# A change to a kernel

A Trainium2 kernel in raw Bass. Each change is traced through the code before it is run; then its result is given, and at the end why.

## The inputs

From the reference program:

~~~python
kernel_name = 'mk_macaron_d1_jaxref_r8_b701f2'
~~~

The reference program's inputs, by name, type and shape:

~~~text
L0_attn_x: float32 [16, 256, 128]
L0_attn_Wq: float32 [128, 512]
L0_attn_Wkv: float32 [128, 128]
L0_attn_Wo: float32 [512, 128]
L0_attn_norm_w: float32 [128]
L0_attn_norm_b: float32 [128]
L0_attn_out_norm_w: float32 [128]
L0_attn_out_norm_b: float32 [128]
L0_ffn_norm1_w: float32 [128]
L0_ffn_norm2_w: float32 [128]
L0_ffn_Wq: float32 [128, 128]
L0_ffn_Wdkv: float32 [64, 128]
L0_ffn_Wuk: float32 [128, 64]
L0_ffn_Wuv: float32 [128, 64]
L0_ffn_Wo: float32 [128, 128]
L0_ffn_ln_g: float32 [64]
L0_ffn_ln_b: float32 [64]
L0_ffn_gate_w: float32 [4, 128]
L0_ffn_gate_b: float32 [4]
L0_ffn_W1: float32 [4, 512, 128]
L0_ffn_b1: float32 [4, 512]
L0_ffn_W2: float32 [4, 128, 512]
L0_ffn_b2: float32 [4, 128]
~~~

## The kernel

This version passes the check below. Parts that the changes do not touch are left out, as marked.

~~~python
from contextlib import ExitStack
import concourse.bass as bass
import numpy as np
from concourse import mybir
F32 = mybir.dt.float32
F32R = mybir.dt.float32r
BF16 = mybir.dt.bfloat16
I32 = mybir.dt.int32
U32 = mybir.dt.uint32
ALU = mybir.AluOpType
ACT = mybir.ActivationFunctionType
AX = mybir.AxisListType
P = 128
NB, SEQ, D = 16, 256, 128
NT = NB * SEQ // P
KT = SEQ // P
MH, MD = 16, 8
HH = MH // 2
LAT = 64
NE, HID = 4, 512
HC = HID // P
AH, AD = 8, 64
PAIRS = AH // 2
# ... lines 24 to 28 left out
ASCALE = float(AD) ** -0.5
def is_int(v):
    return isinstance(v, int)
def due(count):
    return max(count, 0) if is_int(count) else count
def value(eng, count):
    return due(count) if is_int(count) else eng.to_reg(count)
def cols(start, size):
    return slice(start, start + size) if is_int(start) else bass.ds(start, size)
def words(view):
# ... lines 39 to 45 stand in the diff
    pass
X_FIRST = 1
CT = 4
CN = CT * P
CHUNKS = (NB * SEQ + NE * (CN - 1)) // CN
REGION = NB * SEQ
ROW_XN, ROW_U, ROW_X, ROW_ID, ROW_W = 0, D, 2 * D, 3 * D, 3 * D + 8
ROW_BUFS, W_BUFS = 4, 3
# ... lines 54 to 64 left out
def load_inputs(sp, T, A, L):
    tokens = A["x"].rearrange("b (k p) d -> p (b k) d", p=P)
    X = T.X[:, :].rearrange("p (t d) -> p t d", d=D)
    cut = X_FIRST * KT
    sp.dma_start(X[:, 0:cut, :], tokens[:, 0:cut, :]).then_inc(L.first, 16)
    sp.dma_start(T.latent_weights[:, :], A["latent_weights"]).then_inc(L.first, 16)
    sp.dma_start(T.latent_rows[:, :], A["latent_rows"]).then_inc(L.first, 16)
    sp.dma_start(X[:, cut:NT, :], tokens[:, cut:NT, :]).then_inc(L.x, 16)
    sp.dma_start(T.weights[:, :], A["weights"]).then_inc(L.rest, 16)
    sp.dma_start(T.spread[:, :], A["spread"].to_broadcast([P, SPREAD_W])).then_inc(L.rest, 16)
def make_constants(pool, T, L):
# ... lines 76 to 99 left out
    pool.affine_select(out=T.neg[:, :, :], in_=T.neg[:, :, :], compare_op=ALU.is_ge, fill=-BIG, base=0,
                       pattern=[[0, 4], [-1, P]], channel_multiplier=1).then_inc(T.made, 1)
def make_buffers(pool, T, L):
    for buf in range(VA_BUFS):
# ... lines 104 to 106 left out
    for buf in range(VA_BUFS):
        blocks = T.va[buf][:, :].rearrange("p (a c x) -> p a c x", c=3, x=VW)
        ins = pool.memset(blocks[:, :, 0:3:2, MD:MD + 1], 1.0)
# ... lines 110 to 120 left out
SLOTS = len(UNITS)
# ... lines 122 to 124 left out
TURN_ORDER = [turn for s in range(SLOTS) for turn in TURNS[s]]
MISC_BANKS = 3
BANK = {"out_t": 0, "max_t": 1, "wo": 2, "un_t": 0, "gate": 1, "latent": 2, "q": 0, "rank": 1, "latent_t": 2, "v": 0,
        "k": 1, "head_t": 2, "gate_t": 0}
SCORE_SLOTS = {0: (-1, 4), 1: (-1, 5), 2: (0, 0), 3: (0, 1), 4: (0, 2), 5: (0, 3)}
# ... lines 130 to 142 left out
def before(kind, b):
    bank = BANK[kind]
    line = [(k, i + off) for i in range(FIRST_STEP, LAST_STEP) for k, off in TURN_ORDER
            if BANK[k] == bank and 0 <= i + off < NB]
    at = line.index((kind, b))
    return line[at - 1] if at else None
# ... lines 149 to 156 left out
        self.turn = {k: sem(f"mla_{k}_ready") for k, _ in TURN_ORDER}
        self.taken = {k: sem(f"mla_{k}_taken") for k, _ in TURN_ORDER}
# ... lines 159 to 173 left out
        self.exp = [sem(f"mla_exp{v}") for v in range(2)]
        self.masked = [sem(f"mla_masked{g}") for g in range(2)]
        self.ov_full = [sem(f"mla_ov_full{g}") for g in range(2)]
# ... lines 177 to 182 left out
        self.xn = sem("mla_xn")
# ... lines 184 to 186 left out
        self.sorted = [sem(f"mla_sorted{n}") for n in range(2)]
def mla_phase(nc, T, S, base, L=None, A=None):
    tiles = ExitStack()
    with tiles:
        def sb(name, shape, dt=F32):
            return tiles.enter_context(nc.sbuf_tensor(f"mla{base}_{name}", shape, dt))
        def pb(name):
            return tiles.enter_context(nc.psum_tensor(f"mla{base}_{name}", [P, 512], F32))
# ... lines 195 to 212 left out
        mx = [sb(f"mx{n}", [P, KT, MH]) for n in range(2)]
        mt_hi = sb("mt_hi", [MH, SEQ], F32R)
        mt_lo = sb("mt_lo", [MH, SEQ], F32R)
        pr = sb("pr", [P, SLOTS * 2, 512])
        ot = sb("ot", [P, 2, SEQ])
        rec = sb("rec", [P, KT * MH])
# ... lines 219 to 221 left out
        rows = [sb(f"rows{n}", [P, KT, ROW_W]) for n in range(2)]
# ... lines 223 to 240 left out
        ov = pb("ov")
        banks = [pb(f"misc{n}") for n in range(MISC_BANKS)]
        misc = {kind: banks[BANK[kind]] for kind, _ in TURN_ORDER}
        block = tiles.enter_context(nc.Block(f"mla{base}"))
        X = T.X
        def queries(buf, half, used, h, first, size):
            at = h * 2 * SEQ + first
            return T.stack[buf][half * HALF:half * HALF + used, at:at + size]
        def keys(buf, half, used, h, first, size):
            at = (h * 2 + 1) * SEQ + first
# ... lines 251 to 256 left out
        def ok(b):
            return 0 <= b < NB
        def n(b):
            return max(b + base + 1, 0)
# ... lines 261 to 268 left out
        def _(sp):
# ... lines 270 to 403 left out
            def exponentials(b, v):
                for half in range(2):
                    act.wait_ge(S.st_full[half], nu(b, v))
                    act.wait_ge(S.ov_full[v // 3], n(b - 1))
                    act.activation(pr[:, 2 * v + half, :], st[half][:, :], ACT.Exp, scale=MSCALE)\
                        .then_inc(S.exp[half], 1)
# ... lines 410 to 498 left out
            def row_stats(b):
                if L and b == 0:
                    dve.wait_ge(L.first, 3 * 16)
                if L and b == X_FIRST:
                    dve.wait_ge(L.x, 16)
                for k in range(KT):
                    ins = dve.bn_stats(st6[:, k, :], X[:, cols(b * SEQ + k * D, D)])
                ins.then_inc(S.bn, 1)
                dve.wait_ge(S.bn, n(b))
                dve.wait_ge(S.rnorm, n(b - 1))
                for k in range(KT):
                    ins = dve.bn_aggr(mv[:, k, :], st6[:, k, :])
                ins.then_inc(S.stats, 1)
# ... lines 512 to 572 left out
                dve.tensor_tensor(lg[:, :, :], misc["gate"][:, 0:KT * NE].rearrange("p (k e) -> p k e", e=NE),
                                  T.gate_b[:, :].unsqueeze(1).to_broadcast([P, KT, NE]), ALU.add)\
# ... lines 575 to 634 left out
        def _(pe):
# ... lines 636 to 747 left out
            def value_products(b, g):
                if g == 0:
                    pe.wait_ge(S.taken["v"], n(b))
                    pe.wait_ge(S.ov_taken[1], n(b - 1))
                else:
                    pe.wait_ge(S.ov_taken[0], n(b))
                pe.wait_ge(S.masked[g], n(b))
                for kt in range(KT):
                    for half in range(2):
                        for m in range(4):
                            v = 3 * g + (m // 2 if kt == 0 else 2)
                            size = SEQ - kt * P
                            at = (m % 2 if kt == 0 else m) * size
                            block_at = ((kt * HH + 4 * g + m) * 3 + half) * VW
                            ins = pe.matmul(ov[2 * VW * m:2 * VW * (m + 1), kt * P:SEQ],
                                            va[b % VA_BUFS][:, block_at:block_at + 2 * VW],
                                            pr[:, 2 * v + half, at:at + size], start=(kt == 0 and half == 0),
                                            stop=(kt == KT - 1 and half == 1), skip_group_check=True)
                ins.then_inc(S.ov_full[g], 1)
# ... lines 767 to 769 left out
            for i in steps:
                for s in range(SLOTS):
# ... lines 772 to 779 left out
                    off, v = SCORE_SLOTS[s]
# ... lines 781 to 787 left out
        self.rows = [sem(f"moe_rows{n}") for n in range(ROW_BUFS)]
        self.xt_ready = [sem(f"moe_xt_ready{n}") for n in range(2)]
        self.xt = sem("moe_xt")
# ... lines 791 to 797 left out
def moe_phase(nc, T, S, phase, dst):
    tiles = ExitStack()
    with tiles:
        def sb(name, shape, dt=F32):
            return tiles.enter_context(nc.sbuf_tensor(f"moe{phase}_{name}", shape, dt))
        def pb(name):
            return tiles.enter_context(nc.psum_tensor(f"moe{phase}_{name}", [P, 512], F32))
# ... lines 805 to 814 left out
        before = sb("before", [P, CHUNKS])
# ... lines 816 to 823 left out
        rows = [sb(f"rows{n}", [P, CT, ROW_W]) for n in range(ROW_BUFS)]
        xT = [sb(f"xT{n}", [D, CN]) for n in range(2)]
# ... lines 826 to 833 left out
        def n(c):
            return phase * CHUNKS + c + 1
# ... lines 836 to 840 left out
        def _(sp):
# ... lines 842 to 854 left out
        def _(pool):
# ... lines 856 to 867 left out
        def _(act):
            def take_input(c):
                act.wait_ge(S.xt_ready[c % 2], uses(c, 2))
                if c >= 2:
                    act.wait_ge(S.h_full[HC - 1], n(c - 2))
                act.activation(xT[c % 2][:, :], xp[c % 2][:, :], ACT.Copy, scale=T.norm2[:, 0:1]).then_inc(S.xt, 1)
# ... lines 874 to 885 left out
        def _(dve):
# ... lines 887 to 931 left out
            def finish(c):
# ... lines 933 to 939 left out
                dve.tensor_tensor(ys[:, :, :], yb[:, :, :], inputs[:, :, ROW_U:ROW_U + D], ALU.add).then_inc(S.summed, 1)
# ... lines 941 to 943 left out
                dve.scalar_tensor_tensor(o[buf][:, :, :], ys[:, :, :], 0.5, inputs[:, :, ROW_X:ROW_X + D],
                                         op0=ALU.mult, op1=ALU.add).then_inc(S.out, 1)
# ... lines 946 to 953 left out
        def _(pe):
            def turn_input(c):
                buf = c % 2
                pe.wait_ge(S.rows[c % ROW_BUFS], uses(c, ROW_BUFS) * 16)
                if c >= 2:
                    pe.wait_ge(S.xt, n(c - 2))
                for k in range(CT):
                    ins = pe.transpose(xp[buf][:, k * P:(k + 1) * P], rows[c % ROW_BUFS][:, k, ROW_XN:ROW_XN + D], T.ident[:, :])
                ins.then_inc(S.xt_ready[buf], 1)
            def block_in(c, q):
                buf = c % 2
                if q == 0:
                    pe.wait_ge(S.w[c % W_BUFS], uses(c, W_BUFS) * 16)
                    pe.wait_ge(S.xt, n(c))
# ... lines 968 to 981 left out
            for c in range(CHUNKS):
# ... lines 983 to 988 left out
                if c + 1 < CHUNKS:
                    turn_input(c + 1)
# ... lines 991 to 1003 stand in the diff
        self.stats = sem("mqa_stats")
        self.sum_eps = sem("mqa_sum_eps")
        self.load = [sem(f"mqa_load{part}") for part in range(LOADS)]
        self.veps = sem("mqa_veps")
        self.rnorm = sem("mqa_rnorm")
        self.xn = sem("mqa_xn")
        self.turn = {k: sem(f"mqa_{k}_ready") for k, _ in MISC_ORDER}
        self.taken = {k: sem(f"mqa_{k}_taken") for k, _ in MISC_ORDER}
        self.k_hi = sem("mqa_k_hi")
        self.vals = sem("mqa_vals")
# ... lines 1014 to 1028 stand in the diff
        self.o_rnorm = sem("mqa_o_rnorm")
# ... lines 1030 to 1036 stand in the diff
        def sb(name, shape, dt=F32):
            return tiles.enter_context(nc.sbuf_tensor(f"mqa_{name}", shape, dt))
        def pb(name):
            return tiles.enter_context(nc.psum_tensor(f"mqa_{name}", [P, 512], F32))
        st6 = sb("st6", [P, KT, 6])
        mv = sb("mv", [P, KT, 2])
# ... lines 1043 to 1060 stand in the diff
        oveps = sb("oveps", [P, KT])
        ors = sb("ors", [P, KT])
# ... lines 1063 to 1072 stand in the diff
        def ok(b):
# ... lines 1074 to 1094 stand in the diff
                iteration(i, i % 2)
            pairs = (NB - 2 - first) // 2
            with eng.Fori(0, pairs) as j:
                iteration(j * 2 + first, 1)
# ... lines 1099 to 1116 stand in the diff
        def _(pool):
            def row_factors(b):
                count0 = value(pool, n(b))
                count1 = value(pool, n(b - 1))
                pool.wait_ge(T.made, 1)
                pool.wait_ge(S.stats, count0)
                pool.wait_ge(S.xn, count1)
                pool.tensor_scalar(veps[:, 0, :], mv[:, :, 1], EPS5, EPS5 * EPS5, ALU.mult, ALU.add)\
                    .then_inc(S.sum_eps, 1)
                pool.wait_ge(S.sum_eps, due(n(b)))
                pool.tensor_tensor(veps[:, 1, :], veps[:, 0, :], mv[:, :, 1], ALU.add).then_inc(S.veps, 1)
                pool.wait_ge(S.veps, due(n(b)))
                pool.tensor_tensor(rs[:, :], veps[:, 1, :], T.neghalf[:, 0, 0:KT], ALU.pow).then_inc(S.rnorm, 1)
            def out_factors(b):
                count0 = value(pool, n(b))
                pool.wait_ge(T.made, 1)
                pool.wait_ge(S.o_stats, count0)
# ... lines 1134 to 1139 stand in the diff
                pool.tensor_tensor(o_w[:, :, :], o_n[:, :, :], row(T.out_w), ALU.mult).then_inc(S.o_w, 1)
                pool.wait_ge(S.o_w, due(n(b)))
# ... lines 1142 to 1230 stand in the diff
                ins.then_inc(S.bn, 1)
                count0 = value(dve, n(b))
                dve.wait_ge(T.made, 1)
                dve.wait_ge(S.bn, count0)
                for k in range(KT):
                    ins = dve.bn_aggr(mv[:, k, :], st6[:, k, :])
                ins.then_inc(S.stats, 1)
            def norm_rows(b):
                dve.wait_ge(S.rnorm, due(n(b)))
                dve.wait_ge(S.turn["xt"], due(n(b - 1)))
                for k in range(KT):
# ... lines 1242 to 1266 stand in the diff
                ins.then_inc(S.o_bn, 1)
                count0 = value(dve, n(b))
                dve.wait_ge(T.made, 1)
                dve.wait_ge(S.o_bn, count0)
                for k in range(KT):
                    ins = dve.bn_aggr(omv[:, k, :], ost6[:, k, :])
                ins.then_inc(S.o_stats, 1)
            def out_norm(b):
                dve.wait_ge(S.o_rnorm, due(n(b)))
                dve.wait_ge(S.o_w, due(n(b - 1)))
                for k in range(KT):
                    ins = dve.tensor_scalar(o_n[:, k, :], o_sb[:, k, :], omv[:, k, 0:1], ors[:, k:k + 1],
# ... lines 1279 to 1395 stand in the diff
    inv_freq = (np.float32(1.0) / np.float32(10000.0) ** (np.arange(half, dtype=np.float32) / np.float32(half)))
    angle = np.arange(SEQ, dtype=np.float32)[:, None] * inv_freq[None, :].astype(np.float32)
    cos, sin = np.cos(angle).T, np.sin(angle).T
    cos8 = np.concatenate([cos, cos])
    sin8 = np.concatenate([-sin, sin])
    rows = lambda a: np.ascontiguousarray(np.tile(np.repeat(a, HH, axis=0), (2, 1)), dtype=np.float32)
# ... lines 1402 to 1410 left out
def laid_out(v):
# ... lines 1412 to 1414 left out
    a = {
# ... lines 1416 to 1418 left out
        "wuv": np.ascontiguousarray(by_pair(v["L0_ffn_Wuv"]).T), "wo": np.ascontiguousarray(by_pair(v["L0_ffn_Wo"].T)),
# ... lines 1420 to 1426 stand in the diff
        "norm_w": col(v["L0_attn_norm_w"]), "norm_b": col(v["L0_attn_norm_b"]),
        "out_w": v["L0_attn_out_norm_w"].reshape(1, D), "out_b": v["L0_attn_out_norm_b"].reshape(1, D),
        "norm1": col(v["L0_ffn_norm1_w"]), "ln_g": col(v["L0_ffn_ln_g"]), "ln_b": col(v["L0_ffn_ln_b"]),
    }
    experts = [np.concatenate([v["L0_ffn_W1"][e].T, v["L0_ffn_W2"][e].reshape(D, HC, P).transpose(2, 1, 0).reshape(P, HID),
# ... lines 1432 to 1439 left out
def build(nc, A, out):
    ctx = ExitStack()
    with ctx:
        def sb(name, shape, dt=F32):
            return ctx.enter_context(nc.sbuf_tensor(name, shape, dt))
        def sem(name):
            return ctx.enter_context(nc.semaphore(name))
        T = Tiles()
        T.made = sem("made")
        T.X = sb("X", [P, NT * D])
        def packed(name, rows, widths):
            tile = sb(name, [rows, sum(widths.values())])
            at, views = 0, {}
# ... lines 1453 to 1456 left out
        T.latent_weights, lw = packed("latent_weights", P, LATENT_WEIGHTS)
        T.latent_rows, lr = packed("latent_rows", LAT, LATENT_ROWS)
        T.weights, w = packed("weights", P, WEIGHTS)
        T.spread, sw = packed("spread", P, SPREAD)
        T.wdkv, T.wq, T.wq_swap, T.wo = lw["wdkv"], lw["wq"], lw["wq_swap"], lw["wo"]
        T.cos, T.sin, T.norm1 = lw["cos"], lw["sin"], lw["norm1"]
        T.wuk, T.wuk_swap, T.wuv, T.ln_g, T.ln_b = lr["wuk"], lr["wuk_swap"], lr["wuv"], lr["ln_g"], lr["ln_b"]
        T.norm2, T.gate, T.gate_b = w["norm2"], w["gate"], sw["gate_b"]
        T.awq, T.awk, T.awv, T.awo = w["awq"], w["awk"], w["awv"], w["awo"]
        T.norm_w, T.norm_b, T.out_w, T.out_b = w["norm_w"], w["norm_b"], sw["out_w"], sw["out_b"]
        T.stack = [sb(f"stack{n}", [P, HH * 2 * SEQ], F32R) for n in range(STACKS)]
        T.va = [sb(f"va{n}", [P, KT * HH * 3 * VW]) for n in range(VA_BUFS)]
        T.neghalf = sb("neghalf", [P, 2, KT])
        T.powers = sb("powers", [P, 3, KT])
        T.ident, T.ident_bf = sb("ident", [P, P]), sb("ident_bf", [P, P], BF16)
        T.neg = sb("neg", [P, 4, P], BF16)
        T.before, T.ones_bf = sb("before", [P, P], BF16), sb("ones_bf", [P, P], BF16)
        T.rank, T.regions, T.base = sb("rank", [P, KT, NE]), sb("regions", [P, NE]), sb("base", [P, NE])
        T.steps = sb("steps", [P, NE, REGION // CN])
        T.chunk, T.chunk_rows = sb("chunk", [P, NE - 1, CHUNKS]), sb("chunk_rows", [P, CHUNKS])
        T.spare = sb("spare", [P, CT, ROW_W])
        T.sorted_rows = [nc.dram_tensor(f"sorted_rows{n}", (NE * REGION, ROW_W), F32, kind="Internal").ap()
                         for n in range(2)]
        T.middle = nc.dram_tensor("middle", (NB * SEQ, D), F32, kind="Internal").ap()
        T.experts = A["experts"]
# ... lines 1482 to 1499 left out
~~~

## The check

Each version is built for the chip and then run in the instruction-level simulator with its race detector on. The run must end, and the outputs must be finite and agree with the reference within bounds. A version can fail by a data race, a semaphore race, a deadlock, NaN or inf, wrong values, a read of memory that it has not written, or a refusal by the build. The simulator fills memory that was never written with NaN and refuses most reads of bytes that still belong to an earlier tile.

## Change 1, to the kernel above

~~~diff
--- before.py
+++ after.py
@@ -39,7 +39,7 @@
     return view.bitcast(F32)
 LATENT_WEIGHTS = {"wdkv": LAT, "wq": P, "wq_swap": P, "wo": D, "cos": SEQ, "sin": SEQ, "norm1": 1}
 LATENT_ROWS = {"wuk": P, "wuk_swap": P, "wuv": D, "ln_g": 1, "ln_b": 1}
-WEIGHTS = {"norm2": 1, "gate": NE, "awq": AH * P, "awk": P, "awv": AD, "awo": PAIRS * D, "norm_w": 1, "norm_b": 1}
+WEIGHTS = {"norm2": 1, "gate": NE, "awq": AH * AD, "awk": P, "awv": AD, "awo": PAIRS * D, "norm_w": 1, "norm_b": 1}
 SPREAD = {"gate_b": NE, "out_w": D, "out_b": D}
 SPREAD_W = sum(SPREAD.values())
 class Tiles:
@@ -991,13 +991,10 @@
                 block_out(c, 2)
                 block_out(c, 3)
 PR4 = 4
-PT_LAG = 2
-LOADS = 4
-LOADED_FOR = ((0,), (1, 2, 3))
-Q_SLOTS = {3: 0, 5: 1, 6: 2, 7: 3}
-PAIR_SLOTS = {4: (0, 0), 6: (0, 1), 0: (-1, 2), 2: (-1, 3)}
-MULTI_MISC = {0: ("xt", 1), 2: ("kv", 1), 4: ("wo", -1)}
-MISC_ORDER = [MULTI_MISC[s] for s in sorted(MULTI_MISC)]
+LOADS = 5
+LOAD_BATCHES = (1, 3, 4, 4, 4)
+QUERY_SLOTS = {2: (1, 0), 3: (1, 1), 0: (0, 2), 1: (0, 3)}
+MISC_ORDER = (("xt", 1), ("kv", 1), ("wo", -1))
 class MqaSems:
     def __init__(self, sem):
         self.bn = sem("mqa_bn")
@@ -1014,15 +1011,16 @@
         self.q_ready = sem("mqa_q_ready")
         self.q_hi = sem("mqa_q_hi")
         self.q = sem("mqa_q")
-        self.s_full = [sem(f"mqa_s_full{n}") for n in range(2)]
-        self.mx = [sem(f"mqa_mx{n}") for n in range(2)]
-        self.exp = [sem(f"mqa_exp{n}") for n in range(2)]
-        self.pt_full = [sem(f"mqa_pt_full{n}") for n in range(2)]
-        self.pt_sb = [sem(f"mqa_pt_sb{n}") for n in range(2)]
-        self.ov_full = [sem(f"mqa_ov_full{n}") for n in range(2)]
-        self.ov_sb = [sem(f"mqa_ov_sb{n}") for n in range(2)]
-        self.rec = [sem(f"mqa_rec{n}") for n in range(2)]
-        self.pn = [sem(f"mqa_pn{n}") for n in range(2)]
+        self.s_full = [sem(f"mqa_s_full{m}") for m in range(2)]
+        self.mx = [sem(f"mqa_mx{m}") for m in range(2)]
+        self.exp = [sem(f"mqa_exp{m}") for m in range(2)]
+        self.pt_full = [sem(f"mqa_pt_full{m}") for m in range(2)]
+        self.pt_sb = [sem(f"mqa_pt_sb{m}") for m in range(2)]
+        self.ov_full = sem("mqa_ov_full")
+        self.ov_sb = sem("mqa_ov_sb")
+        self.rec = [sem(f"mqa_rec{m}") for m in range(2)]
+        self.pn = [sem(f"mqa_pn{m}") for m in range(2)]
+        self.pn_last = sem("mqa_pn_last")
         self.o_bn = sem("mqa_o_bn")
         self.o_stats = sem("mqa_o_stats")
         self.o_veps = sem("mqa_o_veps")
@@ -1030,7 +1028,6 @@
         self.o_norm = sem("mqa_o_norm")
         self.o_w = sem("mqa_o_w")
         self.o_b = sem("mqa_o_b")
-        self.x = sem("mqa_x")
 def mqa_phase(nc, T, S):
     tiles = ExitStack()
     with tiles:
@@ -1043,18 +1040,18 @@
         veps = sb("veps", [P, 2, KT])
         rs = sb("rs", [P, KT])
         xn = sb("xn", [P, KT, D])
-        xT = sb("xT", [D, SEQ])
+        xT = [sb(f"xT{n}", [D, SEQ]) for n in range(2)]
         k_hi = [sb(f"k_hi{n}", [P, SEQ], F32R) for n in range(2)]
         k_lo = [sb(f"k_lo{n}", [P, SEQ], F32R) for n in range(2)]
         vals = [sb(f"vals{n}", [P, KT, AD]) for n in range(2)]
-        q_all = [sb(f"q_all{n}", [AD, 2 * SEQ]) for n in range(2)]
-        qst = [sb(f"qst{n}", [P, AH * SEQ], F32R) for n in range(2)]
+        q_hi = sb("q_hi", [P, PAIRS, SEQ], F32R)
+        q_lo = sb("q_lo", [P, PAIRS, SEQ], F32R)
         nmax = sb("nmax", [P, AH, KT])
         sums = sb("sums", [P, AH, KT])
         recs = sb("recs", [P, AH, KT])
         pr = sb("pr", [P, PR4, KT, SEQ])
         pt = sb("pt", [P, PR4, KT, SEQ])
-        oT = sb("oT", [P, PAIRS, SEQ])
+        oT = [sb(f"oT{n}", [P, PAIRS, SEQ]) for n in range(2)]
         o_sb = sb("o_sb", [P, KT, D])
         ost6 = sb("ost6", [P, KT, 6])
         omv = sb("omv", [P, KT, 2])
@@ -1063,10 +1060,10 @@
         o_n = sb("o_n", [P, KT, D])
         o_w = sb("o_w", [P, KT, D])
         o_b = sb("o_b", [P, KT, D])
-        sp_ = [pb(f"s{n}") for n in range(2)]
+        sp_ = [[pb(f"s{n}{m}") for m in range(2)] for n in range(2)]
         ptp = pb("ptp")
-        ovp = [pb(f"ov{n}") for n in range(2)]
-        qp = [pb(f"q{n}") for n in range(2)]
+        ovp = pb("ov")
+        qp = pb("q")
         misc = pb("misc")
         block = tiles.enter_context(nc.Block("mqa"))
         X = T.X
@@ -1074,21 +1071,8 @@
             return not is_int(b) or 0 <= b < NB
         def n(b):
             return b + 1
-        def nh(b, h):
-            return b * (AH // 2) + (h // 2 + 1)
-        def nq(b, p):
+        def np_(b, p):
             return b * PAIRS + (p + 1)
-        def np_(b, p):
-            return b * (PAIRS // 2) + (p // 2 + 1)
-        def before(i, kind):
-            here = [(k, i + o) for k, o in MISC_ORDER if ok(i + o)]
-            at = [k for k, _ in here].index(kind)
-            if at:
-                return here[at - 1]
-            if is_int(i):
-                old = [(k, i - 1 + o) for k, o in MISC_ORDER if ok(i - 1 + o)]
-                return old[-1] if old else None
-            return MISC_ORDER[-1][0], i + (MISC_ORDER[-1][1] - 1)
         def run(eng, iteration):
             first = 3
             for i in range(-2, first):
@@ -1099,18 +1083,17 @@
                 iteration(j * 2 + (first + 1), 0)
             for i in range(2 * pairs + first, NB + 2):
                 iteration(i, i % 2)
-        def take(eng, copy, b, h):
-            eng.wait_ge(S.pt_full[h % 2], due(nh(b, h)))
-            if h >= PR4:
-                eng.wait_ge(S.ov_full[(h - PR4) // 2 % 2], due(np_(b, (h - PR4) // 2)))
-            else:
-                eng.wait_ge(S.ov_full[(h + AH - PR4) // 2 % 2], due(np_(b - 1, (h + AH - PR4) // 2)))
-            copy(pt[:, h % PR4, :, :].rearrange("p t q -> p (t q)"), ptp[:, :]).then_inc(S.pt_sb[h % 2], 1)
+        def last_pair(i, j):
+            return (i, j - 1) if j else (i - 1, PAIRS - 1)
+        def value_pair(i, j):
+            return (i, j - 2) if j >= 2 else (i - 1, j + PAIRS - 2)
         @block.sync
         def _(sp):
             tokens = T.middle[:, :].rearrange("(t p) d -> p t d", p=P)
+            to = 0
             for part in range(LOADS):
-                at = slice(part * NT // LOADS, (part + 1) * NT // LOADS)
+                at = slice(to, to + LOAD_BATCHES[part] * KT)
+                to = at.stop
                 sp.dma_start(X[:, :].rearrange("p (t d) -> p t d", d=D)[:, at, :], tokens[:, at, :])\
                     .then_inc(S.load[part], 16)
         @block.gpsimd
@@ -1134,6 +1117,13 @@
                 pool.tensor_scalar(oveps[:, :], omv[:, :, 1], EPS5, None, ALU.add).then_inc(S.o_veps, 1)
                 pool.wait_ge(S.o_veps, due(n(b)))
                 pool.tensor_tensor(ors[:, :], oveps[:, :], T.neghalf[:, 0, 0:KT], ALU.pow).then_inc(S.o_rnorm, 1)
+            def last_probabilities(b, p):
+                h = 2 * p + 1
+                count0 = value(pool, np_(b, p))
+                pool.wait_ge(T.made, 1)
+                pool.wait_ge(S.rec[1], count0)
+                pool.tensor_scalar(pr[:, h % PR4, 1, :], pr[:, h % PR4, 1, :], recs[:, h, 1:2], None, ALU.mult)\
+                    .then_inc(S.pn_last, 1)
             def finish(b):
                 pool.wait_ge(S.o_norm, due(n(b)))
                 row = lambda t: t[:, :].unsqueeze(1).to_broadcast([P, KT, D])
@@ -1142,89 +1132,88 @@
                 pool.tensor_tensor(o_b[:, :, :], o_w[:, :, :], row(T.out_b), ALU.add).then_inc(S.o_b, 1)
                 pool.wait_ge(S.o_b, due(n(b)))
                 at = cols(b * SEQ, SEQ)
-                pool.tensor_tensor(X[:, at], X[:, at], o_b[:, :, :].rearrange("p k d -> p (k d)"), ALU.add)\
-                    .then_inc(S.x, 1)
-            def lower_queries(b, p, buf):
-                pool.wait_ge(S.q_hi, due(nq(b, p)))
-                low = qst[buf][0:AD, 2 * p * SEQ:(2 * p + 2) * SEQ]
-                pool.tensor_tensor(low, q_all[p % 2][:, :], low.bitcast(F32), ALU.subtract).then_inc(S.q, 1)
+                pool.tensor_tensor(X[:, at], X[:, at], o_b[:, :, :].rearrange("p k d -> p (k d)"), ALU.add)
             def iteration(i, par):
-                for s in range(AH):
-                    if s == 2 and ok(i):
-                        lower_queries(i, PAIRS - 1, par)
-                    if s - 1 in Q_SLOTS and ok(i + 1):
-                        lower_queries(i + 1, Q_SLOTS[s - 1], 1 - par)
-                    if s == 1 and ok(i - 2):
+                for j in range(PAIRS):
+                    if j == 1 and ok(i - 2):
+                        out_factors(i - 2)
+                    if j == 2 and ok(i + 2):
+                        row_factors(i + 2)
+                    if j == 3 and ok(i - 2):
                         finish(i - 2)
-                    if s == 2 and ok(i + 2):
-                        row_factors(i + 2)
-                    if s == 5 and ok(i - 1):
-                        out_factors(i - 1)
+                    if ok(i):
+                        last_probabilities(i, j)
             run(pool, iteration)
         @block.scalar
         def _(act):
-            def exponentials(b, h):
-                s = h % 2
-                act.wait_ge(S.mx[s], due(nh(b, h)))
-                if h >= PR4:
-                    act.wait_ge(S.pt_full[s], due(nh(b, h - PR4)))
-                else:
-                    act.wait_ge(S.pt_full[s], due(nh(b - 1, h + AH - PR4)))
+            def exponentials(b, p, m):
+                h = 2 * p + m
+                act.wait_ge(S.mx[m], due(np_(b, p)))
+                act.wait_ge(S.pt_full[m], due(np_(b, p) - 2))
                 for t in range(KT):
-                    ins = act.activation(pr[:, h % PR4, t, :], sp_[s][:, t * SEQ:(t + 1) * SEQ], ACT.Exp,
+                    ins = act.activation(pr[:, h % PR4, t, :], sp_[p % 2][m][:, t * SEQ:(t + 1) * SEQ], ACT.Exp,
                                          bias=nmax[:, h, t:t + 1], accum_out=sums[:, h, t:t + 1])
-                ins.then_inc(S.exp[s], 1)
-            def take_transposes(b, h):
-                take(act, lambda dst, src: act.activation(dst, src, ACT.Copy), b, h)
-            def upper_queries(b, p, buf):
-                act.wait_ge(S.q_ready, due(nq(b, p)))
-                act.wait_ge(S.s_full[1], due(nh(b - 2, 2 * p + 1)))
-                act.activation(qst[buf][:, 2 * p * SEQ:(2 * p + 2) * SEQ], qp[p % 2][:, :], ACT.Copy)
-                act.wait_ge(S.q, due(nq(b, p) - 2))
-                act.activation(q_all[p % 2][:, :], qp[p % 2][0:AD, :], ACT.Copy).then_inc(S.q_hi, 1)
-            def take_pair(b, p):
-                act.wait_ge(S.ov_full[p % 2], due(np_(b, p)))
-                act.wait_ge(S.turn["wo"], due(n(b - 1)))
-                act.activation(oT[:, p, :], ovp[p % 2][:, 0:SEQ], ACT.Copy).then_inc(S.ov_sb[p % 2], 1)
+                ins.then_inc(S.exp[m], 1)
+            def take_transposes(b, p, m):
+                act.wait_ge(S.pt_full[m], due(np_(b, p)))
+                act.wait_ge(S.ov_full, due(np_(b, p) - 2))
+                act.activation(pt[:, (2 * p + m) % PR4, :, :].rearrange("p t q -> p (t q)"), ptp[:, :], ACT.Copy)\
+                    .then_inc(S.pt_sb[m], 1)
+            def upper_queries(b, p):
+                act.wait_ge(S.q_ready, due(np_(b, p)))
+                for m in range(2):
+                    act.wait_ge(S.s_full[m], due(np_(b - 1, p)))
+                act.activation(q_hi[:, p, :], qp[:, 0:SEQ], ACT.Copy).then_inc(S.q_hi, 1)
+            def take_pair(b, p, buf):
+                act.wait_ge(S.ov_full, due(np_(b, p)))
+                act.wait_ge(S.turn["wo"], due(n(b - 2)))
+                act.activation(oT[buf][:, p, :], ovp[:, 0:SEQ], ACT.Copy).then_inc(S.ov_sb, 1)
+            def take_input(b, buf):
+                act.wait_ge(S.turn["xt"], due(n(b)))
+                act.wait_ge(S.q_ready, due(np_(b - 2, PAIRS - 1)))
+                act.activation(xT[buf][:, :], misc[:, 0:SEQ], ACT.Identity, scale=T.norm_w[:, 0:1],
+                               bias=T.norm_b[:, 0:1]).then_inc(S.taken["xt"], 1)
+            def take_keys(b, buf):
+                act.wait_ge(S.turn["kv"], due(n(b)))
+                for m in range(2):
+                    act.wait_ge(S.s_full[m], due(np_(b - 2, PAIRS - 1)))
+                act.wait_ge(S.ov_full, due(np_(b - 2, PAIRS - 1)))
+                act.activation(k_hi[buf][:, :], misc[:, 0:SEQ], ACT.Copy, scale=ASCALE).then_inc(S.k_hi, 1)
+                act.activation(vals[buf][:, :, :].rearrange("p k d -> p (k d)"), misc[:, SEQ:SEQ + KT * AD], ACT.Copy)\
+                    .then_inc(S.vals, 1)
+            def take_output(b):
+                act.wait_ge(S.turn["wo"], due(n(b)))
+                act.wait_ge(S.o_norm, due(n(b - 1)))
+                act.activation(o_sb[:, :, :].rearrange("p k d -> p (k d)"), misc[:, 0:KT * D], ACT.Copy)\
+                    .then_inc(S.taken["wo"], 1)
             def iteration(i, par):
-                for s in range(AH):
-                    if s == 0 and ok(i):
-                        upper_queries(i, PAIRS - 1, par)
-                    if s - 1 in Q_SLOTS and ok(i + 1):
-                        upper_queries(i + 1, Q_SLOTS[s - 1], 1 - par)
-                    h = s - PT_LAG
-                    if h % 2 == 1:
-                        if h >= 0 and ok(i):
-                            take_transposes(i, h)
-                        if h < 0 and ok(i - 1):
-                            take_transposes(i - 1, h + AH)
-                    if ok(i):
-                        exponentials(i, s)
-                    if s == 0 and ok(i + 1):
-                        b = i + 1
-                        act.wait_ge(S.turn["xt"], due(n(b)))
-                        act.wait_ge(S.q_ready, due(nq(b - 1, PAIRS - 1)))
-                        act.activation(xT[:, :], misc[:, 0:SEQ], ACT.Identity, scale=T.norm_w[:, 0:1],
-                                       bias=T.norm_b[:, 0:1]).then_inc(S.taken["xt"], 1)
-                    if s in PAIR_SLOTS:
-                        off, p = PAIR_SLOTS[s]
-                        if ok(i + off):
-                            take_pair(i + off, p)
-                    if s == 2 and ok(i + 1):
-                        b, buf = i + 1, 1 - par
-                        act.wait_ge(S.turn["kv"], due(n(b)))
-                        act.wait_ge(S.s_full[1], due(nh(b - 2, AH - 1)))
-                        act.wait_ge(S.ov_full[1], due(np_(b - 2, PAIRS - 1)))
-                        act.activation(k_hi[buf][:, :], misc[:, 0:SEQ], ACT.Copy, scale=ASCALE)\
-                            .then_inc(S.k_hi, 1)
-                        act.activation(vals[buf][:, :, :].rearrange("p k d -> p (k d)"),
-                                       misc[:, SEQ:SEQ + KT * AD], ACT.Copy).then_inc(S.vals, 1)
+                for j in range(PAIRS):
+                    if j == 0 and ok(i - 2):
+                        take_output(i - 2)
+                    if j == 1 and ok(i + 1):
+                        take_input(i + 1, 1 - par)
+                    if j == 2 and ok(i + 1):
+                        take_keys(i + 1, 1 - par)
+                    b, p = last_pair(i, j)
+                    if ok(b):
+                        take_transposes(b, p, 0)
+                    off, q = QUERY_SLOTS[j]
+                    if ok(i + off):
+                        upper_queries(i + off, q)
+                    for m in range(2):
+                        if ok(i):
+                            exponentials(i, j, m)
+                    if ok(b):
+                        take_transposes(b, p, 1)
+                    b, p = value_pair(i, j)
+                    if ok(b):
+                        take_pair(b, p, par if j >= 2 else 1 - par)
             run(act, iteration)
         @block.vector
         def _(dve):
             def row_stats(b):
                 if is_int(b) and b < 2:
-                    for part in LOADED_FOR[b]:
+                    for part in ((0,), range(1, LOADS))[b]:
                         dve.wait_ge(S.load[part], 16)
                 for k in range(KT):
                     ins = dve.bn_stats(st6[:, k, :], X[:, cols(b * SEQ + k * D, D)])
@@ -1242,25 +1231,29 @@
                     ins = dve.tensor_scalar(xn[:, k, :], X[:, cols(b * SEQ + k * D, D)], mv[:, k, 0:1],
                                             rs[:, k:k + 1], ALU.subtract, ALU.mult)
                 ins.then_inc(S.xn, 1)
-            def maximum(b, h):
-                s = h % 2
-                dve.wait_ge(S.s_full[s], due(nh(b, h)))
-                dve.wait_ge(S.exp[s], due(nh(b, h) - (AH // 2)))
-                dve.tensor_reduce(nmax[:, h, :], sp_[s][:, :].rearrange("p (t k) -> p t k", t=KT), AX.X, ALU.max,
-                                  negate=True).then_inc(S.mx[s], 1)
-            def probabilities(b, h):
-                s = h % 2
-                dve.wait_ge(S.exp[s], due(nh(b, h)))
-                dve.reciprocal(recs[:, h, :], sums[:, h, :]).then_inc(S.rec[s], 1)
-                dve.wait_ge(S.rec[s], due(nh(b, h)))
-                for t in range(KT):
+            def maximum(b, p, m):
+                h = 2 * p + m
+                dve.wait_ge(S.s_full[m], due(np_(b, p)))
+                dve.tensor_reduce(nmax[:, h, :], sp_[p % 2][m][:, :].rearrange("p (t k) -> p t k", t=KT), AX.X, ALU.max,
+                                  negate=True).then_inc(S.mx[m], 1)
+            def lower_queries(b, p):
+                dve.wait_ge(S.q_hi, due(np_(b, p)))
+                dve.tensor_tensor(q_lo[:, p, :], qp[:, 0:SEQ], q_hi[:, p, :].bitcast(F32), ALU.subtract).then_inc(S.q, 1)
+            def probabilities(b, p, m):
+                h = 2 * p + m
+                dve.wait_ge(S.exp[m], due(np_(b, p)))
+                dve.reciprocal(recs[:, h, :], sums[:, h, :]).then_inc(S.rec[m], 1)
+                dve.wait_ge(S.rec[m], due(np_(b, p)))
+                for t in range(KT - m):
                     ins = dve.tensor_scalar(pr[:, h % PR4, t, :], pr[:, h % PR4, t, :], recs[:, h, t:t + 1], None,
                                             ALU.mult)
-                ins.then_inc(S.pn[s], 1)
+                ins.then_inc(S.pn[m], 1)
+            def lower_keys(b, buf):
+                dve.wait_ge(S.k_hi, due(n(b)))
+                dve.wait_ge(S.vals, due(n(b)))
+                dve.scalar_tensor_tensor(k_lo[buf][:, :], misc[:, 0:SEQ], ASCALE, k_hi[buf][:, :].bitcast(F32),
+                                         op0=ALU.mult, op1=ALU.subtract).then_inc(S.taken["kv"], 1)
             def out_rows(b):
-                dve.wait_ge(S.turn["wo"], due(n(b)))
-                dve.tensor_copy(o_sb[:, :, :].rearrange("p k d -> p (k d)"), misc[:, 0:KT * D])\
-                    .then_inc(S.taken["wo"], 1)
                 dve.wait_ge(S.taken["wo"], due(n(b)))
                 for k in range(KT):
                     ins = dve.bn_stats(ost6[:, k, :], o_sb[:, k, :])
@@ -1279,117 +1272,115 @@
                                             ALU.subtract, ALU.mult)
                 ins.then_inc(S.o_norm, 1)
             def iteration(i, par):
-                for s in range(AH):
-                    if ok(i):
-                        maximum(i, s)
-                    if s == 3 and ok(i + 1):
-                        b, buf = i + 1, 1 - par
-                        dve.wait_ge(S.k_hi, due(n(b)))
-                        dve.wait_ge(S.vals, due(n(b)))
-                        dve.scalar_tensor_tensor(k_lo[buf][:, :], misc[:, 0:SEQ], ASCALE,
-                                                 k_hi[buf][:, :].bitcast(F32), op0=ALU.mult, op1=ALU.subtract)\
-                            .then_inc(S.taken["kv"], 1)
-                    if s and ok(i):
-                        probabilities(i, s - 1)
-                    if s == 0 and ok(i - 1):
-                        probabilities(i - 1, AH - 1)
-                    h = s - PT_LAG
-                    if s == 4 and ok(i - 1):
-                        out_rows(i - 1)
-                    if s == 7 and ok(i - 1):
-                        out_norm(i - 1)
-                    if h % 2 == 0:
-                        if h >= 0 and ok(i):
-                            take(dve, dve.tensor_copy, i, h)
-                        if h < 0 and ok(i - 1):
-                            take(dve, dve.tensor_copy, i - 1, h + AH)
-                    if s == 5 and ok(i + 2):
+                for j in range(PAIRS):
+                    for m in range(2):
+                        if ok(i):
+                            maximum(i, j, m)
+                    off, q = QUERY_SLOTS[j]
+                    if ok(i + off):
+                        lower_queries(i + off, q)
+                    if j == 2 and ok(i + 1):
+                        lower_keys(i + 1, 1 - par)
+                    for m in range(2):
+                        if ok(i):
+                            probabilities(i, j, m)
+                    if j == 0 and ok(i - 2):
+                        out_rows(i - 2)
+                    if j == 1 and ok(i + 2):
+                        row_stats(i + 2)
+                    if j == 2 and ok(i - 2):
+                        out_norm(i - 2)
+                    if j == 3 and ok(i + 2):
                         norm_rows(i + 2)
-                    if s == 4 and ok(i + 2):
-                        row_stats(i + 2)
             run(dve, iteration)
         @block.tensor
         def _(pe):
-            def scores(b, h, buf):
-                s = h % 2
-                pe.wait_ge(S.q, due(nq(b, h // 2)))
-                if h == 0:
+            def scores(b, p, buf):
+                pe.wait_ge(S.q, due(np_(b, p)))
+                if p == 0:
                     pe.wait_ge(S.taken["kv"], due(n(b)))
-                pe.wait_ge(S.exp[s], due(nh(b, h) - 1))
+                for m in range(2):
+                    pe.wait_ge(S.exp[m], due(np_(b, p) - 2))
                 for t in range(KT):
-                    q = qst[buf][:, h * SEQ + t * P:h * SEQ + (t + 1) * P]
-                    out = sp_[s][:, t * SEQ:(t + 1) * SEQ]
-                    pe.matmul(out, q, k_lo[buf][:, :], start=(t == 0), stop=False, skip_group_check=True)
-                    ins = pe.matmul(out, q, k_hi[buf][:, :], start=False, stop=(t == KT - 1),
-                                    skip_group_check=True)
-                ins.then_inc(S.s_full[s], 1)
-            def transposes(b, h):
-                s = h % 2
-                pe.wait_ge(S.pn[s], due(nh(b, h)))
-                pe.wait_ge(S.pt_sb[1 - s], due(nh(b, h - 1) if h else nh(b - 1, AH - 1)))
+                    for r, (q, k) in enumerate(((q_lo, k_hi[buf]), (q_hi, k_lo[buf]), (q_hi, k_hi[buf]))):
+                        for m in range(2):
+                            rows = slice(AD * m, AD * (m + 1))
+                            ins = pe.matmul(sp_[p % 2][m][:, t * SEQ:(t + 1) * SEQ], q[rows, p, t * P:(t + 1) * P],
+                                            k[rows, :], start=(t == 0 and r == 0), stop=(t == KT - 1 and r == 2),
+                                            skip_group_check=True)
+                            if t == KT - 1 and r == 2:
+                                ins.then_inc(S.s_full[m], 1)
+            def transposes(b, p, m):
+                h = 2 * p + m
+                pe.wait_ge(S.pn[m], due(np_(b, p)))
+                if m:
+                    pe.wait_ge(S.pn_last, due(np_(b, p)))
+                    pe.wait_ge(S.pt_sb[0], due(np_(b, p)))
+                else:
+                    pe.wait_ge(S.pt_sb[1], due(np_(b, p) - 1))
                 for kt in range(KT):
                     for t in range(KT):
                         at = kt * SEQ + t * P
-                        ins = pe.transpose(ptp[:, at:at + P], pr[:, h % PR4, t, kt * P:(kt + 1) * P],
-                                           T.ident[:, :])
-                ins.then_inc(S.pt_full[s], 1)
+                        ins = pe.transpose(ptp[:, at:at + P], pr[:, h % PR4, t, kt * P:(kt + 1) * P], T.ident[:, :])
+                ins.then_inc(S.pt_full[m], 1)
+            def queries(b, p, buf):
+                pe.wait_ge(S.taken["xt"], due(n(b)))
+                pe.wait_ge(S.q, due(np_(b, p) - 1))
+                pe.matmul(qp[:, 0:SEQ], T.awq[:, p * P:(p + 1) * P], xT[buf][:, :], start=True, stop=True)\
+                    .then_inc(S.q_ready, 1)
             def value_products(b, p, buf):
-                for s in range(2):
-                    pe.wait_ge(S.pt_sb[s], due(nh(b, 2 * p + s)))
-                pe.wait_ge(S.ov_sb[p % 2], due(np_(b, p) - 1))
+                for m in range(2):
+                    pe.wait_ge(S.pt_sb[m], due(np_(b, p)))
+                pe.wait_ge(S.ov_sb, due(np_(b, p) - 1))
                 for kt in range(KT):
                     for m in range(2):
-                        ins = pe.matmul(ovp[p % 2][AD * m:AD * (m + 1), 0:SEQ], vals[buf][:, kt, :],
+                        ins = pe.matmul(ovp[AD * m:AD * (m + 1), 0:SEQ], vals[buf][:, kt, :],
                                         pt[:, (2 * p + m) % PR4, kt, :], start=(kt == 0), stop=(kt == KT - 1),
                                         skip_group_check=True)
-                ins.then_inc(S.ov_full[p % 2], 1)
-            def turn(kind, b):
-                if kind == "xt":
-                    pe.wait_ge(S.xn, due(n(b)))
-                    for k in range(KT):
-                        ins = pe.transpose(misc[:, k * P:(k + 1) * P], xn[:, k, :], T.ident[:, :])
-                elif kind == "kv":
-                    pe.matmul(misc[:, 0:SEQ], T.awk[:, :], xT[:, :], start=True, stop=True)
-                    for k in range(KT):
-                        ins = pe.matmul(misc[:, SEQ + k * AD:SEQ + (k + 1) * AD], xT[:, k * P:(k + 1) * P],
-                                        T.awv[:, :], start=True, stop=True)
-                else:
-                    for r in range(2):
-                        pe.wait_ge(S.ov_sb[r], due(np_(b, PAIRS - 2 + r)))
-                    for k in range(KT):
-                        for p in range(PAIRS):
-                            ins = pe.matmul(misc[:, k * D:(k + 1) * D], oT[:, p, k * P:(k + 1) * P],
-                                            T.awo[:, p * D:(p + 1) * D], start=(p == 0), stop=(p == PAIRS - 1))
-                return ins
+                ins.then_inc(S.ov_full, 1)
+            def turn_input(b):
+                pe.wait_ge(S.taken["wo"], due(n(b - 3)))
+                pe.wait_ge(S.xn, due(n(b)))
+                for k in range(KT):
+                    ins = pe.transpose(misc[:, k * P:(k + 1) * P], xn[:, k, :], T.ident[:, :])
+                ins.then_inc(S.turn["xt"], 1)
+            def keys_and_values(b, buf):
+                pe.wait_ge(S.taken["xt"], due(n(b)))
+                pe.matmul(misc[:, 0:SEQ], T.awk[:, :], xT[buf][:, :], start=True, stop=True)
+                for k in range(KT):
+                    ins = pe.matmul(misc[:, SEQ + k * AD:SEQ + (k + 1) * AD], xT[buf][:, k * P:(k + 1) * P],
+                                    T.awv[:, :], start=True, stop=True)
+                ins.then_inc(S.turn["kv"], 1)
+            def output(b, k, buf):
+                if k == 0:
+                    pe.wait_ge(S.taken["kv"], due(n(min(b + 2, NB - 1) if is_int(b) else b + 2)))
+                    pe.wait_ge(S.ov_sb, due(np_(b, PAIRS - 1)))
+                for p in range(PAIRS):
+                    ins = pe.matmul(misc[:, k * D:(k + 1) * D], oT[buf][:, p, k * P:(k + 1) * P],
+                                    T.awo[:, p * D:(p + 1) * D], start=(p == 0), stop=(p == PAIRS - 1))
+                if k == KT - 1:
+                    ins.then_inc(S.turn["wo"], 1)
             def iteration(i, par):
-                for s in range(AH):
+                for j in range(PAIRS):
                     if ok(i):
-                        scores(i, s, par)
-                    if s in MULTI_MISC:
-                        kind, off = MULTI_MISC[s]
-                        if ok(i + off):
-                            prev = before(i, kind)
-                            if prev:
-                                pe.wait_ge(S.taken[prev[0]], due(n(prev[1])))
-                            turn(kind, i + off).then_inc(S.turn[kind], 1)
-                    if s in Q_SLOTS and ok(i + 1):
-                        b, p = i + 1, Q_SLOTS[s]
-                        pe.wait_ge(S.taken["xt"], due(n(b)))
-                        pe.wait_ge(S.q_hi, due(nq(b, p) - 2))
-                        for m in range(2):
-                            h2 = 2 * p + m
-                            ins = pe.matmul(qp[p % 2][:, m * SEQ:(m + 1) * SEQ], T.awq[:, h2 * P:(h2 + 1) * P],
-                                            xT[:, :], start=True, stop=True)
-                        ins.then_inc(S.q_ready, 1)
-                    h = s - PT_LAG
-                    if h < 0 and ok(i - 1):
-                        transposes(i - 1, h + AH)
-                    if s in PAIR_SLOTS:
-                        off, p = PAIR_SLOTS[s]
-                        if ok(i + off):
-                            value_products(i + off, p, (par + off) % 2)
-                    if h >= 0 and ok(i):
-                        transposes(i, h)
+                        scores(i, j, par)
+                    b, p = last_pair(i, j)
+                    if ok(b):
+                        transposes(b, p, 0)
+                    off, q = QUERY_SLOTS[j]
+                    if ok(i + off):
+                        queries(i + off, q, (par + off) % 2)
+                    c, v = value_pair(i, j)
+                    if ok(c):
+                        value_products(c, v, par if j >= 2 else 1 - par)
+                    if ok(b):
+                        transposes(b, p, 1)
+                    if j == 0 and ok(i + 1):
+                        turn_input(i + 1)
+                    if j == 1 and ok(i + 1):
+                        keys_and_values(i + 1, 1 - par)
+                    if j >= 2 and ok(i - 1):
+                        output(i - 1, j - 2, 1 - par)
             run(pe, iteration)
 def rotary_tables():
     half = MD // 2
@@ -1420,7 +1411,7 @@
         "wdkv": np.ascontiguousarray(v["L0_ffn_Wdkv"].T), "cos": cos, "sin": sin,
         "norm2": col(v["L0_ffn_norm2_w"]), "gate": np.ascontiguousarray(v["L0_ffn_gate_w"].T),
         "gate_b": v["L0_ffn_gate_b"].reshape(1, NE),
-        "awq": np.ascontiguousarray(np.repeat(v["L0_attn_Wq"].reshape(D, AH, 1, AD), 2, axis=2).reshape(D, AH * P)),
+        "awq": np.ascontiguousarray(v["L0_attn_Wq"].reshape(D, AH * AD)),
         "awk": np.ascontiguousarray(np.concatenate([v["L0_attn_Wkv"][:, :AD]] * 2, axis=1)),
         "awv": np.ascontiguousarray(v["L0_attn_Wkv"][:, AD:]),
         "awo": np.ascontiguousarray(v["L0_attn_Wo"].reshape(PAIRS, P, D).transpose(1, 0, 2).reshape(P, PAIRS * D)),
~~~

### Trace

1. Hunks in order.
- `WEIGHTS["awq"]`: width AH*P = 1024 becomes AH*AD = 512.
- Constants: five loads, `LOAD_BATCHES`, `QUERY_SLOTS`, a literal `MISC_ORDER`.
- `MqaSems`: `ov_full` and `ov_sb` become single, `pn_last` is new, `x` goes.
- Tiles: `xT` and `oT` doubled; `q_hi`, `q_lo` replace `q_all`, `qst`. PSUM: `sp_` 2x2, `ptp`, `ovp`, `qp`, `misc`.
- Helpers: `np_` counts pairs; `last_pair`, `value_pair` added; `before`, `take`, `nh`, `nq` removed.
- Sync: loads by batch.
- Pool: `last_probabilities` added, `lower_queries` removed, the X add loses its increment.
- ACT: pair loop; takes xt, kv, wo, all transposes, query uppers.
- DVE: query lowers, keys, probabilities with `KT - m`.
- PE: row-tiled scores, pair queries, split output.
- Host `awq` layout.

2. Space and names. PSUM: 4 + 1 + 1 + 1 + 1 = 8 banks of 2 KiB, exactly the eight banks. SBUF per partition: `q_all` 4 KiB and `qst` 16 KiB leave; `q_hi`, `q_lo` add 8 KiB, `xT` 1 KiB, `oT` 4 KiB; weights drop 2 KiB. It shrinks. `MISC_ORDER` still supplies pairs to `self.turn` and `self.taken`.

3. Loads. The batches sum to 16, times KT = 32 = NT. `row_stats(0)` waits for part 0 (batch 0); `row_stats(1)` waits for parts 1 to 4. Later batches follow on DVE. Closed.

4. Weights. `T.awq[:, p*P:(p+1)*P]` now holds heads 2p and 2p+1, 64 columns each, 4*128 = 512. The product puts head 2p on partitions 0-63 and 2p+1 on 64-127. `awk` is duplicated, so `k_hi` and `k_lo` carry the keys on both halves. The three products hi/lo, lo/hi and hi/hi give the score less the tiny lo/lo term.

5. Do the two row tiles of `scores` write one bank? They write `sp_[p % 2][m]`, a different bank for each m. The Trainium skill's PSUM page forbids different row tiles in one bank at the same time; that is avoided. `start` comes at t=0, r=0 only; columns 256-511 find cleared bits and overwrite at first touch. Then r=1, 2 accumulate. Each m's last matmul increments its own `s_full[m]`.

6. Score bank reuse. `pe.wait_ge(S.exp[m], due(np_(b, p) - 2))`: PAIRS = 4 is even, so pair p-2 is the previous owner. For b=0, p=2 the wait is 1, met by exp of pair 0. Exp follows `mx`, so DVE's read is over as well. The removed explicit wait in `maximum` for `nmax` is covered: `s_full` of (b, p) implies exponentials two pairs back, later than (b-1, p).

7. Probabilities. `pr` slot h%4 was used by pair p-2; ACT waits `pt_full[m] >= np_-2`. For m=1 DVE scales t=0 and Pool scales t=1 after `rec[1]`, which follows exp. `transposes` for m=1 waits `pn[1]` and `pn_last`. Can DVE rewrite `recs` under Pool? The next write for that h is four pairs later and needs an exp whose `pt_full` already needed a later `pn_last`. Closed. Pool touches SBUF only.

8. `ptp`. m=0 waits `pt_sb[1] >= np_-1`, m=1 waits `pt_sb[0] >= np_`: strict alternation with the ACT copies. `pt` slots: ACT waits `ov_full >= np_-2`, the former reader. `ovp`: PE waits `ov_sb >= np_-1`.

9. Queries. In iteration i the order is (i,2), (i,3), (i+1,0), (i+1,1), so `S.q` values rise one at a time. `qp` goes PE, ACT (`q_ready`), DVE (`q_hi`), PE (`S.q >= np_-1`). `q_hi[:, p]` is overwritten only after both `s_full >= np_(b-1, p)`; `q_lo` follows through `q_hi`. DVE has just one PSUM operand there. First use: `scores(0,0)` needs `queries(0,0)` at i=-1, j=2, with xt(0) taken at i=-1, j=1 from rows normalised at i=-2, j=3.

10. `xT`, keys, values. `xT[buf]` is rewritten after `q_ready >= np_(b-2, 3)`; kv(b-2) lies earlier on PE, whose matmuls complete in program order by the TensorE page. `take_keys(i+1)` waits for scores and value products of i-1 through pair 3; that value product runs at iteration i, j=1, before the step that needs it.

11. `misc`. Middle trip i=5: turn_input(6) waits `taken["wo"] >= 4` (batch 3); kv(6) waits xt taken 7; output(4) waits `taken["kv"] >= 7`. ACT and DVE reads of kv are sequenced by `k_hi` and `vals`.
Tail: at i=15 turn_input(16) is absent, and output(14) waits `taken["kv"] >= n(15)`, which does not cover ACT's read of output(13). Is that read ordered? Output(14) also waits `ov_sb >= np_(14,3)`, incremented by ACT's `take_pair` at i=15, j=1, after `take_output(13)` at j=0. The PSUM page states that ScalarE's queue is strict FIFO, so that increment comes after the earlier read. At i=16 output(15) is covered likewise by take_pair(15,3) behind take_output(14).

12. Output rows. `oT[b % 2]` is rewritten after `turn["wo"] >= n(b-2)`. `o_sb` is rewritten after `o_norm >= n(b-1)`. `omv`, `ors` and `o_n` keep their waits; Pool's `finish(b-1)` precedes `out_factors(b)`. Buffer parities: output(i-1) uses 1-par, take_pair par for j>=2 and 1-par otherwise, which match.

13. Deadlock, step j. PE scores need the exponentials and queries of earlier steps. `transposes(last,0)` needs ACT and DVE of step j-1. `queries` needs step j-1, or xt. `transposes(last,1)` needs ACT's first copy of step j, which comes before ACT's wait on `q_ready`. ACT's head waits (wo, xt, kv) are met by PE's previous step. PE's output at j=2 waits DVE's `lower_keys`, which waits for ACT's head and the query upper, and PE has issued those queries already. Pool's `out_factors` at j=1 needs DVE j=0; `row_factors` at j=2 needs DVE j=1; DVE's `norm_rows` at j=3 needs Pool j=2. No cycle.

14. Loop bounds. Python trips -2..2, five register pairs 3..12, then 13..17. In the loop i+2 <= 14, so the unclamped `b + 2` is valid. At i=17 batch 15 is taken, normalised and added.

15. `S.x`. No printed line waits on it, and the code after the phase is left out; the X add is the last work of each `finish`. The next phase comes after the Block ends. A waiter cannot be ruled out from the left-out lines, though none shows.

16. Weighing. No fault follows from the printed lines. The riskiest access is output(14) over `misc` while output(13) may be unread; `pe.wait_ge(S.ov_sb, due(np_(b, PAIRS - 1)))` closes it through ACT's order. The residual risk is the dropped `S.x` increment, or a detector stricter about that ordering. The forecast is a pass.

Verdict before the run: it passes the check (chance of passing: 83 in 100).

### Result

The version passed the check. It also gave the right result on a Trainium2 chip.

## Why change 1 passed

A near version deadlocked:

~~~text
DeadlockException: Deadlock detected!
simulate(): machine quiescent with 33 timeline(s) still parked — deadlock:
  core 0 I-10600: parked on SemWait { wait: SyncWait { sync_type: semaphore, id: 235, ant_name: Some("mqa_ov_sb"), wait_mode: sem_ge_imm, wait_value: Some(5), wait_reg: None }, receive_overhead_ns: 29 }
  core 0 I-11731: parked on SemWait { wait: SyncWait { sync_type: semaphore, id: 97, ant_name: Some("barrier_Pool_Activation_PE_DVE_SP_release"), wait_mode: sem_ge_imm, wait_value: Some(1), wait_reg: None }, receive_overhead_ns: 0 }
[cut]
~~~

From that version to this one (the hunks that bear on the fault; 8 others are left out):

~~~diff
--- before.py
+++ after.py
@@ -1052,5 +1052,5 @@
         pr = sb("pr", [P, PR4, KT, SEQ])
         pt = sb("pt", [P, PR4, KT, SEQ])
-        oT = sb("oT", [P, PAIRS, SEQ])
+        oT = [sb(f"oT{n}", [P, PAIRS, SEQ]) for n in range(2)]
         o_sb = sb("o_sb", [P, KT, D])
         ost6 = sb("ost6", [P, KT, 6])
@@ -1162,8 +1165,8 @@
                     act.wait_ge(S.s_full[m], due(np_(b - 1, p)))
                 act.activation(q_hi[:, p, :], qp[:, 0:SEQ], ACT.Copy).then_inc(S.q_hi, 1)
-            def take_pair(b, p):
+            def take_pair(b, p, buf):
                 act.wait_ge(S.ov_full, due(np_(b, p)))
-                act.wait_ge(S.turn["wo"], due(n(b - 1)))
-                act.activation(oT[:, p, :], ovp[:, 0:SEQ], ACT.Copy).then_inc(S.ov_sb, 1)
+                act.wait_ge(S.turn["wo"], due(n(b - 2)))
+                act.activation(oT[buf][:, p, :], ovp[:, 0:SEQ], ACT.Copy).then_inc(S.ov_sb, 1)
             def take_input(b, buf):
                 act.wait_ge(S.turn["xt"], due(n(b)))
@@ -1205,5 +1208,5 @@
                     b, p = value_pair(i, j)
                     if ok(b):
-                        take_pair(b, p)
+                        take_pair(b, p, par if j >= 2 else 1 - par)
             run(act, iteration)
         @block.vector
@@ -1348,10 +1352,10 @@
                                     T.awv[:, :], start=True, stop=True)
                 ins.then_inc(S.turn["kv"], 1)
-            def output(b, k):
+            def output(b, k, buf):
                 if k == 0:
                     pe.wait_ge(S.taken["kv"], due(n(min(b + 2, NB - 1) if is_int(b) else b + 2)))
                     pe.wait_ge(S.ov_sb, due(np_(b, PAIRS - 1)))
                 for p in range(PAIRS):
-                    ins = pe.matmul(misc[:, k * D:(k + 1) * D], oT[:, p, k * P:(k + 1) * P],
+                    ins = pe.matmul(misc[:, k * D:(k + 1) * D], oT[buf][:, p, k * P:(k + 1) * P],
                                     T.awo[:, p * D:(p + 1) * D], start=(p == 0), stop=(p == PAIRS - 1))
                 if k == KT - 1:
@@ -1377,5 +1381,5 @@
                         keys_and_values(i + 1, 1 - par)
                     if j >= 2 and ok(i - 1):
-                        output(i - 1, j - 2)
+                        output(i - 1, j - 2, 1 - par)
             run(pe, iteration)
 def rotary_tables():
~~~

The easiest place to break is the loop between PE and ACT over `oT`. The passing `take_pair` waits `act.wait_ge(S.turn["wo"], due(n(b - 2)))` and writes `oT[buf]`. `output(b - 2)` increments that semaphore at iteration b-1, j=3, before PE reaches the value products of batch b, so the wait can be met.

The near version had one `oT` and waited `due(n(b - 1))`. At i=1, j=3, `value_pair` gives (1, 1), and `value_products` waits `S.ov_sb` for `np_(b, p) - 1` = 5. This is the printed "mqa_ov_sb" wait with value 5; `output` waits only for multiples of 4. The fifth increment is `take_pair(1, 0)`, which there needed `turn["wo"]` at 1. That comes from `output(0, 1)`, which the PE program issues after `value_products(1, 1)` in the same j. PE thus waits for ACT, and ACT for a later PE instruction.

The message names the semaphore and value; the ACT half is read from the code: only `take_pair(1, 0)` makes the fifth increment, and its wait needs an instruction that PE has not reached. The deciding rule comes from the code: a wait must not depend on an increment placed later on the queue that it blocks.

The trace in hindsight. The forecast was right. Step 13 decided liveness, but its walk leaves out `take_pair`'s wait on `turn["wo"]` and the `S.ov_sb` wait of `value_products`, the two edges of the near version's deadlock. Step 12 quotes the `n(b-2)` wait only for overwriting `oT`. Step 16 ranks the `misc` tail as riskiest, while the near run shows the `oT` turn was closer to failing. The result settles for the detector the doubt of step 11 about ACT's read of `output(13)`, and that of step 15 about the removed `S.x`, which rested on left-out lines.

To carry over. When a pipelined change moves an output product to the end of a later iteration, trace each buffer-free wait to its increment and check that this increment is not queued behind an instruction that needs what the waiting engine does behind that wait. With the end of the product queued behind the next batch's value products here, `oT` got two buffers and a wait two batches back.
